# A change to a kernel

A Trainium2 kernel in Tile for eight cores. Each change is traced through the code before it is run; then its result is given, and at the end why.

## The inputs

From the reference program:

~~~python
kernel_name = 'mk_seq_preln_d1_jaxref_r8_53ecdb'
~~~

The reference program's inputs, by name, type and shape, before any split over the cores:

~~~text
L0_attn_input_states: bfloat16 [2, 512, 512]
L0_attn_in_proj_w: bfloat16 [18560, 512]
L0_attn_conv_w: bfloat16 [10240, 1, 4]
L0_attn_conv_b: bfloat16 [10240]
L0_attn_dt_bias: bfloat16 [128]
L0_attn_A_log: bfloat16 [128]
L0_attn_D: bfloat16 [128]
L0_attn_norm_w: bfloat16 [8192]
L0_attn_out_w: bfloat16 [512, 8192]
L0_ffn_w1: bfloat16 [1376, 512]
L0_ffn_w3: bfloat16 [1376, 512]
L0_ffn_w2: bfloat16 [512, 1376]
L0_ffn_lora_A1: bfloat16 [16, 512]
L0_ffn_lora_B1: bfloat16 [1376, 16]
L0_ffn_lora_A3: bfloat16 [16, 512]
L0_ffn_lora_B3: bfloat16 [1376, 16]
L0_ffn_lora_A2: bfloat16 [16, 1376]
L0_ffn_lora_B2: bfloat16 [512, 16]
~~~

## The kernel

This version passes the check below.

~~~python
import concourse.bass as bass
from concourse import mybir
from concourse.masks import make_identity
AF = mybir.ActivationFunctionType
ALU = mybir.AluOpType
BF = mybir.dt.bfloat16
F32 = mybir.dt.float32
GROUP = [list(range(8))]
ALL = ("core_a", "core_b", "hbm")
EPS = 1e-5
def input_shard_spec():
    return {
        "L0_attn_dt_bias": (ALL,),
        "L0_attn_A_log": (ALL,),
        "L0_attn_D": (ALL,),
        "L0_attn_norm_w": (ALL,),
        "L0_attn_out_w": (None, ALL),
    }
def kernel(tc, ins, outs):
    nc = tc.nc
    ins = {k: v[:] for k, v in ins.items()}
    V, S, G, PE, SY = nc.vector, nc.scalar, nc.gpsimd, nc.tensor, nc.sync
    x = ins["L0_attn_input_states"]
    w_in = ins["L0_attn_in_proj_w"]
    conv_w = ins["L0_attn_conv_w"]
    conv_b = ins["L0_attn_conv_b"]
    out = outs[0]
    pid = nc.partition_id()
    with (
        tc.sbuf_pool(name="const", bufs=1) as cp,
        tc.sbuf_pool(name="work", bufs=2) as wp,
        tc.psum_pool(name="psum", bufs=1) as pp,
    ):
        def one(name):
            return pp.tile([128, 512], F32, tag="one", bufs=4, name=name)
        def big(name):
            return pp.tile([128, 1024], F32, tag="big", bufs=2, name=name)
        S.preload_act_table_set("natural_log_exp_and_others")
        x_sb = cp.tile([128, 8, 512], BF, name="x_sb", tag="xp")
        xr = x.rearrange("b (a p) f -> p (b a) f", p=128)
        wdtT = cp.tile([128, 4, 16], BF, name="wdtT")
        wbcT = cp.tile([128, 4, 256], BF, name="wbcT")
        wxT = cp.tile([128, 4, 1024], BF, name="wxT", tag="wx")
        wgT = cp.tile([128, 4, 1024], BF, name="wgT", tag="wg")
        wdn = cp.tile([16, 512], BF, name="wdn")
        owT = cp.tile([128, 8, 512], BF, name="owT")
        cw = cp.tile([128, 10, 4], BF, name="cw")
        alog = cp.tile([128, 16], BF, name="alog")
        dtb = cp.tile([128, 16], BF, name="dtb")
        dsk = cp.tile([128, 16], BF, name="dsk")
        cbb = cp.tile([128, 10], BF, name="cbb")
        nw = cp.tile([128, 8], BF, name="nw")
        def load_x(q):
            SY.dma_start(out=x_sb[:, 2 * q:2 * q + 2, :], in_=xr[:, 2 * q:2 * q + 2, :])
        def load_wx(q):
            SY.dma_start_transpose(out=wxT[:, :, 512 * q:512 * q + 512],
                                   in_=w_in[bass.ds(8192 + pid * 1024 + 512 * q, 512), :])
        SY.dma_start(out=x_sb[:, 0, :], in_=xr[:, 0, :])
        SY.dma_start(out=x_sb[:, 1, :], in_=xr[:, 1, :])
        load_x(1)
        load_wx(0)
        load_x(2)
        load_x(3)
        load_wx(1)
        ident = cp.tile([128, 128], BF, name="ident")
        make_identity(nc, ident[:])
        ones = cp.tile([128, 128], BF, name="ones")
        V.memset(ones[:], 1.0)
        mhalf = cp.tile([128, 8], F32, name="mhalf")
        V.memset(mhalf[:], -0.5)
        epsc = cp.tile([128, 1], F32, name="epsc")
        V.memset(epsc[:], EPS)
        tri = cp.tile([128, 128], BF, name="tri")
        G.affine_select(out=tri[:], in_=ones[:], compare_op=ALU.is_ge, fill=0.0, base=0,
                        pattern=[[1, 128]], channel_multiplier=-1)
        tgt = cp.tile([128, 128], BF, name="tgt")
        G.affine_select(out=tgt[:], in_=ones[:], compare_op=ALU.is_gt, fill=0.0, base=0,
                        pattern=[[-1, 128]], channel_multiplier=1)
        G.dma_start(out=wdn[:], in_=w_in[bass.ds(18432 + pid * 16, 16), :])
        for hh in range(2):
            G.dma_start(out=cw[:, 8 + hh, :], in_=conv_w[bass.ds(8192 + 1024 * hh + pid * 128, 128), 0, :])
        G.dma_start(out=cw[:, 0:8, :],
                    in_=conv_w[bass.ds(pid * 1024, 1024), 0, :].rearrange("(j p) k -> p j k", p=128))
        G.dma_start(out=dtb[:], in_=ins["L0_attn_dt_bias"].unsqueeze(0).to_broadcast([128, 16]))
        G.dma_start(out=alog[:], in_=ins["L0_attn_A_log"].unsqueeze(0).to_broadcast([128, 16]))
        for q in range(2):
            SY.dma_start_transpose(out=wbcT[:, :, 128 * q:128 * q + 128],
                                   in_=w_in[bass.ds(16384 + 1024 * q + pid * 128, 128), :])
        SY.dma_start(out=cbb[:, 0:8], in_=conv_b[bass.ds(pid * 1024, 1024)].rearrange("(j p) -> p j", p=128))
        for hh in range(2):
            SY.dma_start(out=cbb[:, 8 + hh:9 + hh], in_=conv_b[bass.ds(8192 + 1024 * hh + pid * 128, 128)].unsqueeze(1))
        SY.dma_start(out=nw[:], in_=ins["L0_attn_norm_w"].rearrange("(j p) -> p j", p=128))
        SY.dma_start(out=dsk[:], in_=ins["L0_attn_D"].unsqueeze(0).to_broadcast([128, 16]))
        SY.dma_start_transpose(out=wgT[:], in_=w_in[bass.ds(pid * 1024, 1024), :])
        SY.dma_start_transpose(out=owT[:], in_=ins["L0_attn_out_w"])
        w1T = cp.tile([128, 4, 1376], BF, name="w1T")
        w3T = cp.tile([128, 4, 1376], BF, name="w3T")
        aT = cp.tile([128, 4, 64], BF, name="aT")
        a2T = cp.tile([128, 11, 16], BF, name="a2T")
        bnat = cp.tile([128, 11, 64], BF, name="bnat")
        b2nat = cp.tile([128, 4, 16], BF, name="b2nat")
        SEG = [[0, 1, 2, 3], [4, 5, 6], [7]]
        xown = [cp.tile([16 * len(sg), 512], BF, name=f"xown{z}") for z, sg in enumerate(SEG)]
        sel = cp.tile([128, 4, 64], BF, name="sel")
        def load_ffn_a():
            SY.dma_start_transpose(out=w1T[:], in_=ins["L0_ffn_w1"])
            SY.dma_start_transpose(out=w3T[:], in_=ins["L0_ffn_w3"])
            SY.dma_start_transpose(out=aT[:, :, 0:16], in_=ins["L0_ffn_lora_A1"])
            SY.dma_start_transpose(out=aT[:, :, 32:48], in_=ins["L0_ffn_lora_A3"])
            SY.dma_start_transpose(out=a2T[:, 0:10, :], in_=ins["L0_ffn_lora_A2"][:, 0:1280])
            SY.dma_start_transpose(out=a2T[:, 10:11, :], in_=ins["L0_ffn_lora_A2"][:, 1248:1376])
            G.memset(a2T[0:32, 10, :], 0.0)
        def load_ffn_b():
            w2T = cp.tile([128, 11, 512], BF, name="w2T", tag="w2")
            SY.dma_start_transpose(out=w2T[:, 0:10, :], in_=ins["L0_ffn_w2"][:, 0:1280])
            SY.dma_start_transpose(out=w2T[:, 10:11, :], in_=ins["L0_ffn_w2"][:, 1248:1376])
            G.memset(w2T[0:32, 10, :], 0.0)
            for c0, nm in ((0, "L0_ffn_lora_B1"), (32, "L0_ffn_lora_B3")):
                SY.dma_start(out=bnat[:, 0:10, c0:c0 + 16], in_=ins[nm][0:1280, :].rearrange("(t p) r -> p t r", p=128))
                SY.dma_start(out=bnat[:, 10, c0:c0 + 16], in_=ins[nm][1248:1376, :])
            SY.dma_start(out=b2nat[:], in_=ins["L0_ffn_lora_B2"].rearrange("(t p) r -> p t r", p=128))
            for z, sg in enumerate(SEG):
                for e, i in enumerate(sg):
                    b, c = divmod(i, 4)
                    SY.dma_start(out=xown[z][16 * e:16 * e + 16, :], in_=x[b, bass.ds(128 * c + pid * 16, 16), :])
            return w2T
        rx = cp.tile([128, 3, 2048], BF, name="rx", tag="w2")
        zero = cp.tile([128, 512], BF, name="zero", tag="mine0")
        V.memset(zero[:], 0.0)
        rx2 = cp.tile([128, 2048], BF, name="rx2", tag="part0")
        trix = rx[:, 0, :].rearrange("p (t h) -> p t h", h=16)
        diag = cp.tile([128, 24, 128], BF, name="diag")
        V.memset(aT[:], 0.0)
        V.memset(bnat[:], 0.0)
        G.memset(sel[:], 0.0)
        for c in range(4):
            G.tensor_copy(sel[:, c, 16 * c:16 * c + 16], ident[:, 0:16])
            for r in range(1, 8):
                G.tensor_tensor(sel[:, c, 16 * c:16 * c + 16], sel[:, c, 16 * c:16 * c + 16],
                                ident[:, 16 * r:16 * r + 16], ALU.add)
        cwf = cp.tile([128, 40], F32, name="cwf")
        cbf = cp.tile([128, 10], F32, name="cbf")
        nwf = cp.tile([128, 8], F32, name="nwf")
        xnT = cp.tile([128, 4, 1024], BF, name="xnT", tag="xnT")
        mv = cp.tile([128, 8, 2], F32, name="mv")
        rs = cp.tile([128, 8], F32, name="rs")
        def ln1(q):
            sl = slice(2 * q, 2 * q + 2)
            sts = []
            for i in (2 * q, 2 * q + 1):
                st = wp.tile([128, 6], F32, name="st")
                V.bn_stats(out=st[:], in_=x_sb[:, i, :])
                sts.append(st)
            for i, st in zip((2 * q, 2 * q + 1), sts):
                V.bn_aggr(out=mv[:, i, :], in_=st[:])
            S.activation(rs[:, sl], mv[:, sl, 1], AF.Ln, bias=epsc[:, 0:1])
            S.activation(rs[:, sl], rs[:, sl], AF.Exp, scale=-0.5)
        def ln1b(q):
            xn = wp.tile([128, 2, 512], BF, name="xn", tag="xdt")
            for z, i in enumerate((2 * q, 2 * q + 1)):
                V.tensor_scalar(xn[:, z, :], x_sb[:, i, :], mv[:, i, 0:1], rs[:, i:i + 1], ALU.subtract, ALU.mult)
            for z, i in enumerate((2 * q, 2 * q + 1)):
                pt = pp.tile([128, 1024], BF, tag="one", bufs=4, name="ptx")
                for k in range(4):
                    PE.transpose(pt[:, 128 * k:128 * k + 128], xn[:, z, 128 * k:128 * k + 128], ident[:])
                S.copy(xnT[:, :, 128 * i:128 * i + 128], pt[:, 0:512].rearrange("p (k t) -> p k t", k=4))
        E_ = mybir.EngineType
        region = tc.manual_schedule(engines={E_.PE, E_.DVE, E_.Activation, E_.Pool})
        region.__enter__()
        pre = [cp.tile([128, 10, 516], BF, name=f"pre{b}", tag=f"pre{b}") for b in range(2)]
        for b in range(2):
            V.memset(pre[b][:, :, 0:3], 0.0)
        G.tensor_copy(cwf[:], cw[:].rearrange("p j k -> p (j k)"))
        for j in range(32, 40):
            G.tensor_scalar(diag[:, j - 16, :], ident[:], cwf[:, j:j + 1], None, ALU.mult)
        G.tensor_copy(cbf[:], cbb[:])
        G.tensor_copy(nwf[:], nw[:])
        for j in range(8):
            for k in (2, 3):
                G.tensor_scalar(diag[:, 2 * j + k - 2, :], ident[:], cwf[:, 4 * j + k:4 * j + k + 1], None, ALU.mult)
        pw = one("pwarm")
        for i in range(13):
            PE.matmul(pw[:], ones[:], zero[:], start=True, stop=True)
        ln1(0)
        ln1(1)
        ln1b(0)
        ln1b(1)
        ptd = pp.tile([128, 1024], BF, tag="one", bufs=4, name="ptd")
        for k in range(4):
            PE.transpose(ptd[:, 16 * k:16 * k + 16], wdn[:, 128 * k:128 * k + 128], ident[0:16, 0:16])
        S.copy(wdtT[:].rearrange("p k h -> p (k h)"), ptd[:, 0:64])
        def proj(b, j, act=False):
            ps = one("pproj")
            for k in range(4):
                lhsT = wxT[:, k, 128 * j:128 * j + 128] if j < 8 else wbcT[:, k, 128 * (j - 8):128 * (j - 7)]
                PE.matmul(ps[:], lhsT, xnT[:, k, 512 * b:512 * b + 512], start=(k == 0), stop=(k == 3))
            if act:
                S.copy(pre[b][:, j, 3:515], ps[:])
            else:
                V.tensor_copy(pre[b][:, j, 3:515], ps[:])
        ln1(2)
        ln1(3)
        proj(0, 0)
        proj(0, 1)
        proj(0, 2)
        proj(0, 3)
        ln1b(2)
        ln1b(3)
        pdt = one("pdt")
        proj(0, 4, True)
        V.tensor_copy(trix, tri[:].unsqueeze(2).to_broadcast([128, 128, 16]))
        for i in range(8):
            for k in range(4):
                PE.matmul(pdt[:, 16 * i:16 * i + 16], xnT[:, k, 128 * i:128 * i + 128], wdtT[:, k, :],
                          start=(k == 0), stop=(k == 3))
        v = cp.tile([128, 8, 16], F32, name="v")
        na = cp.tile([128, 8, 16], F32, name="na")
        dt = cp.tile([128, 8, 16], F32, name="dt")
        dtbf = cp.tile([128, 8, 16], BF, name="dtbf")
        aexp = cp.tile([128, 16], F32, name="aexp")
        dA = cp.tile([128, 8, 16], F32, name="dA")
        dAh = cp.tile([128, 8, 16], BF, name="dAh")
        dAl = cp.tile([128, 8, 16], BF, name="dAl")
        S.activation(aexp[:], alog[:], AF.Exp)
        V.tensor_tensor(v[:], pdt[:, 0:128].rearrange("p (c h) -> p c h", c=8),
                        dtb[:].unsqueeze(1).to_broadcast([128, 8, 16]), ALU.add)
        V.scalar_tensor_tensor(na[:], v[:], -1.0, v[:], ALU.mult, ALU.min)
        S.activation(na[:], na[:], AF.Exp)
        S.activation(na[:], na[:], AF.Ln, bias=1.0)
        V.scalar_tensor_tensor(dt[:], v[:], 0.0, na[:], ALU.max, ALU.add)
        V.scalar_tensor_tensor(dA[:], dt[:], -1.0, aexp[:].unsqueeze(1).to_broadcast([128, 8, 16]),
                               ALU.mult, ALU.mult)
        V.tensor_copy(dAh[:], dA[:])
        dec = cp.tile([128, 3, 128], F32, name="dec")
        ecum = dec[:, 0, :].rearrange("p (c h) -> p c h", c=8)
        wst = cp.tile([128, 8, 16], BF, name="wst")
        cdec = cp.tile([128, 8, 16], BF, name="cdec")
        def decays():
            pcu = one("pcu")
            for m, lt in enumerate((tri, tgt, ones)):
                for z, d in enumerate((dAh, dAl)):
                    PE.matmul(pcu[:, 128 * m:128 * m + 128], lt[:], d[:].rearrange("p c h -> p (c h)"),
                              start=(z == 0), stop=(z == 1))
            S.activation(dec[:].rearrange("p m f -> p (m f)"), pcu[:, 0:384], AF.Exp)
        def decays2():
            V.tensor_tensor(wst[:], dec[:, 1, :].rearrange("p (c h) -> p c h", c=8), dt[:], ALU.mult)
            V.tensor_copy(cdec[:], dec[:, 2, :].rearrange("p (c h) -> p c h", c=8))
        L = cp.tile([128, 8, 16, 128], BF, name="L")
        Rs = {}
        def mk_R(c):
            R = (rx2[:] if c % 3 == 2 else rx[:, 1 + c % 3, :]).rearrange("p (t h) -> p t h", h=16)
            eng = G if c in (4, 7) else V
            eng.tensor_tensor(R, trix, dAh[:, c, :].unsqueeze(1).to_broadcast([128, 128, 16]), ALU.mult)
            Rs[c] = R
        def diff(c, q):
            R = Rs[c]
            pd = one("pd")
            PE.matmul(pd[:], tgt[:], R[:, 32 * q:32 * q + 32, :].rearrange("p t h -> p (t h)"),
                      start=True, stop=True)
            S.activation(L[:, c, :, 32 * q:32 * q + 32].rearrange("p h t -> p t h"),
                         pd[:].rearrange("p (t h) -> p t h", h=16), AF.Exp)
        bT = cp.tile([64, 11, 128], BF, name="bT")
        b2T = cp.tile([16, 512], BF, name="b2T")
        st_ = {}
        tc_ = {}
        def conv_t(b, j, pool=False):
            if j == 0:
                tc_[b] = cp.tile([128, 8, 512], BF, name=f"ct{b}", tag=("xp", "wx")[b])
            t1 = wp.tile([128, 512], BF, name="t1", tag="xw")
            if pool:
                G.tensor_scalar(t1[:], pre[b][:, j, 1:513], cwf[:, 4 * j + 1:4 * j + 2], None, ALU.mult)
            else:
                S.activation(t1[:], pre[b][:, j, 1:513], AF.Copy, scale=cwf[:, 4 * j + 1:4 * j + 2])
            V.tensor_scalar(tc_[b][:, j, :], pre[b][:, j, 0:512], cwf[:, 4 * j:4 * j + 1], cbf[:, j:j + 1],
                            ALU.mult, ALU.add)
            V.tensor_tensor(tc_[b][:, j, :], tc_[b][:, j, :], t1[:], ALU.add)
        def conv_bc(b):
            for m, nm in ((0, "BT"), (1, "CT")):
                t = cp.tile([128, 512], BF, name=f"{nm}{b}")
                ps = one("pbc")
                for k in range(4):
                    PE.matmul(ps[:], diag[:, 16 + 4 * m + k, :], pre[b][:, 8 + m, k:k + 512],
                              start=(k == 0), stop=(k == 3))
                S.activation(t[:], ps[:], AF.Silu, bias=cbf[:, 8 + m:9 + m])
                st_[nm, b] = t
        def bc2(b):
            bn = cp.tile([128, 4, 128], BF, name=f"Bn{b}")
            gm = cp.tile([128, 4, 128], BF, name=f"gm{b}")
            BT, CT = st_["BT", b], st_["CT", b]
            pt = pp.tile([128, 1024], BF, tag="one", bufs=4, name="ptb")
            for c in range(4):
                PE.transpose(pt[:, 128 * c:128 * c + 128], BT[:, 128 * c:128 * c + 128], ident[:])
            V.tensor_copy(bn[:].rearrange("p c n -> p (c n)"), pt[:, 0:512])
            pG = one("pG")
            for c in range(4):
                tsl = slice(128 * c, 128 * c + 128)
                PE.matmul(pG[:, tsl], BT[:, tsl], CT[:, tsl], start=True, stop=True)
            V.tensor_tensor(gm[:], pG[:].rearrange("p (c t) -> p c t", c=4),
                            tri[:].unsqueeze(1).to_broadcast([128, 4, 128]), ALU.mult)
            st_["Bn", b], st_["gm", b] = bn, gm
        def conv_x(i):
            b, c = divmod(i, 4)
            xt = wp.tile([128, 64, 16], BF, name="xt", bufs=2)
            for hf in range(2):
                ps = one("pcv")
                for jj in range(4):
                    j = 4 * hf + jj
                    o = ps[:, 128 * jj:128 * jj + 128]
                    PE.matmul(o, tc_[b][:, j, 128 * c:128 * c + 128], ident[:], start=(jj == 0), stop=False,
                              skip_group_check=True)
                    for k in (2, 3):
                        PE.matmul(o, pre[b][:, j, 128 * c + k:128 * c + k + 128], diag[:, 2 * j + k - 2, :],
                                  start=False, stop=(k == 3), skip_group_check=True)
                S.activation(xt[:, :, 8 * hf:8 * hf + 8].rearrange("p q h -> p h q"),
                             ps[:].rearrange("p (h q) -> p h q", h=8), AF.Silu)
            st_["xt", i] = xt
        def gate(i, hf):
            if hf == 0:
                st_["sg", i] = wp.tile([128, 1024], BF, name="sg", bufs=3)
            sg = st_["sg", i]
            ps = one("pg")
            for k in range(4):
                PE.matmul(ps[:], xnT[:, k, 128 * i:128 * i + 128], wgT[:, k, 512 * hf:512 * hf + 512],
                          start=(k == 0), stop=(k == 3))
            S.activation(sg[:, 512 * hf:512 * hf + 512], ps[:], AF.Silu)
        def hb(ap):
            return ap.unsqueeze(1).to_broadcast([128, 64, 16])
        def h3(ap):
            return ap.rearrange("p (h q) -> p h q", h=16)
        def prep_v(i):
            b, c = divmod(i, 4)
            V.tensor_tensor(L[:, i], L[:, i], st_["gm", b][:, c, :].unsqueeze(1).to_broadcast([128, 16, 128]),
                            ALU.mult)
            xdt = wp.tile([128, 64, 16], BF, name="xdt")
            V.tensor_tensor(xdt[:], st_["xt", i][:], hb(dtbf[:, i, :]), ALU.mult)
            st_["xdt", i] = xdt
        def prep_g(i):
            xt = st_["xt", i]
            if i % 4 < 3:
                xw = wp.tile([128, 64, 16], BF, name="xw")
                (V if i == 0 else G).tensor_tensor(xw[:], xt[:], hb(wst[:, i, :]), ALU.mult)
                st_["xw", i] = xw
            xd = wp.tile([128, 16, 64], BF, name="xd")
            G.tensor_tensor(xd[:], xt[:].rearrange("p q h -> p h q"),
                            dsk[:].unsqueeze(2).to_broadcast([128, 16, 64]), ALU.mult)
            st_["xd", i] = xd
        def core_pe(i):
            b, c = divmod(i, 4)
            tsl = slice(128 * c, 128 * c + 128)
            if c > 0:
                if c < 3:
                    st_["sn", i] = wp.tile([128, 1024], BF, name="sn")
                    G.tensor_tensor(h3(st_["sn", i][:]), h3(st_["S", b][:]),
                                    cdec[:, i, :].unsqueeze(2).to_broadcast([128, 16, 64]), ALU.mult)
                pi = big("pi")
                for hf in range(2):
                    PE.matmul(pi[:, 512 * hf:512 * hf + 512], st_["CT", b][:, tsl],
                              st_["S", b][:, 512 * hf:512 * hf + 512], start=True, stop=True)
                z = wp.tile([128, 1024], BF, name="z", bufs=1)
                V.tensor_tensor(h3(z[:]), h3(pi[:]), ecum[:, i, :].unsqueeze(2).to_broadcast([128, 16, 64]), ALU.mult)
                st_["z", i] = z
            py = big("py")
            M, xdt = L[:, i], st_["xdt", i]
            for h in range(16):
                PE.matmul(py[:, 64 * h:64 * h + 64], M[:, h, :], xdt[:, :, h], start=True, stop=True)
            xd = st_["xd", i][:].rearrange("p h q -> p (h q)")
            if c > 0:
                V.tensor_tensor(st_["z", i][:], st_["z", i][:], xd, ALU.add)
                xd = st_["z", i][:]
            y = L[:, i, 0:8, :].rearrange("p h t -> p (h t)")
            V.tensor_tensor(y, py[:], xd, ALU.add)
            V.tensor_tensor(y, y, st_["sg", i][:], ALU.mult)
            st_["g", i] = y
            if c < 3:
                sn = st_["sn", i] if c > 0 else wp.tile([128, 1024], BF, name="sn")
                for hf in range(2):
                    ps = one("pst")
                    PE.matmul(ps[:], st_["Bn", b][:, c, :],
                              st_["xw", i][:, :, 8 * hf:8 * hf + 8].rearrange("p q h -> p h q"),
                              start=True, stop=True)
                    hs = slice(512 * hf, 512 * hf + 512)
                    if c > 0:
                        V.tensor_tensor(sn[:, hs], ps[:], sn[:, hs], ALU.add)
                    else:
                        S.copy(sn[:, hs], ps[:])
                st_["S", b] = sn
        def tr_g(i):
            g = st_["g", i]
            ss = wp.tile([128, 2], F32, name="ss")
            pt = pp.tile([128, 1024], BF, tag="one", bufs=4, name="ptg")
            for j in range(8):
                PE.transpose(pt[:, 128 * j:128 * j + 128], g[:, 128 * j:128 * j + 128], ident[:])
            gT = L[:, i, 8:16, :].rearrange("p h t -> p (h t)")
            S.copy(gT, pt[:])
            S.activation(st_["sg", i][:], g, AF.Square, accum_out=ss[:, 0:1])
            V.tensor_scalar(ss[:, 1:2], ss[:, 0:1], 1.0 / 1024, EPS, ALU.mult, ALU.add)
            G.tensor_tensor(ss[:, 1:2], ss[:, 1:2], mhalf[:, 0:1], ALU.pow)
            st_["gT", i], st_["ss", i] = gT, ss
        def outproj(i):
            b, c = divmod(i, 4)
            gT, ss = st_["gT", i], st_["ss", i]
            po = one("po")
            for j in range(8):
                PE.matmul(po[:], gT[:, 128 * j:128 * j + 128], owT[:, j, :], start=(j == 0), stop=(j == 7))
            if i == 4:
                part[1] = cp.tile([128, 4, 512], BF, name="part1", tag="xp")
            S.activation(part[b][:, c, :], po[:], AF.Copy, scale=ss[:, 1:2])
        part = [cp.tile([128, 4, 512], BF, name="part0", tag="part0"), None]
        recv, every = {}, {}
        mine = [cp.tile([16 * len(sg), 512], BF, name=f"mine{z}", tag=f"mine{z}") for z, sg in enumerate(SEG)]
        def exchange(z):
            b, n = SEG[z][0] // 4, len(SEG[z])
            c0 = SEG[z][0] % 4
            if z == 0:
                st_["recv"] = cp.tile([128, 8, 512], BF, name="recv", tag="pre0")
            recv[z] = st_["recv"][:, SEG[z][0]:SEG[z][0] + n, :]
            with tc.collective(replica_groups=GROUP, shared_outs=[recv[z]], sems=1) as cc:
                (rsem,) = cc.sems
                inc = cc.remote_dma_broadcast_einops(recv[z], part[b][:, c0:c0 + n, :], remote_sem=rsem,
                                                     rearrange="R (S a) c f -> S (R a) c f", sizes={"S": 8})
                cc.wait_inc(rsem, inc, acquire=[recv[z]])
        def lora_prep():
            pt = pp.tile([128, 1024], BF, tag="one", bufs=4, name="ptl")
            for t in range(8):
                PE.transpose(pt[0:64, 128 * t:128 * t + 128], bnat[:, t, :], ident[:])
            V.tensor_copy(bT[:, 0:8, :].rearrange("p t f -> p (t f)"), pt[0:64, :])
            pt = pp.tile([128, 1024], BF, tag="one", bufs=4, name="ptl")
            for t in range(3):
                PE.transpose(pt[0:64, 128 * t:128 * t + 128], bnat[:, 8 + t, :], ident[:])
            for t in range(4):
                PE.transpose(pt[0:16, 384 + 128 * t:512 + 128 * t], b2nat[:, t, :], ident[:])
            V.tensor_copy(bT[:, 8:11, :].rearrange("p t f -> p (t f)"), pt[0:64, 0:384])
            V.tensor_scalar(b2T[:], pt[0:16, 384:896], 2.0, None, ALU.mult)
        def ffn_a1(z):
            n = len(SEG[z])
            N = 16 * n
            ps = one("pr")
            PE.matmul(ps[0:N, :], ident[0:N, 0:N], xown[z][:], start=True, stop=False)
            for c in range(n):
                PE.matmul(ps[0:N, :], sel[:, c, 0:N], recv[z][:, c, :], start=False, stop=(c == n - 1))
            x1 = wp.tile([N, 512], F32, name="x1")
            st = wp.tile([N, 6], F32, name="st2")
            m2 = wp.tile([N, 4], F32, name="m2")
            V.bn_stats(out=st[:], in_=ps[0:N, :])
            V.bn_aggr(out=m2[:, 0:2], in_=st[:])
            V.tensor_scalar(m2[:, 2:3], m2[:, 1:2], EPS, None, ALU.add)
            G.tensor_tensor(m2[:, 3:4], m2[:, 2:3], mhalf[0:N, 0:1], ALU.pow)
            S.copy(x1[:], ps[0:N, :])
            xn = wp.tile([N, 512], BF, name="xn2", bufs=1)
            V.tensor_scalar(xn[:], ps[0:N, :], m2[:, 0:1], m2[:, 3:4], ALU.subtract, ALU.mult)
            st_["xn2", z], st_["x1", z] = xn, x1
        def ffn_a2(z):
            N = 16 * len(SEG[z])
            xn = st_["xn2", z]
            pt = pp.tile([128, 1024], BF, tag="one", bufs=4, name="pt2")
            for k in range(4):
                PE.transpose(pt[:, N * k:N * k + N], xn[:, 128 * k:128 * k + 128], ident[0:N, 0:N])
            xT = wp.tile([128, 4, N], BF, name="xT2")
            st_["xT", z] = xT
            V.tensor_copy(xT[:].rearrange("p k t -> p (k t)"), pt[:, 0:4 * N])
        def ffn_low(z):
            N = 16 * len(SEG[z])
            xT = st_["xT", z]
            pl = one("pl")
            for k in range(4):
                PE.matmul(pl[0:64, 0:N], aT[:, k, :], xT[:, k, :], start=(k == 0), stop=(k == 3))
            low = wp.tile([64, N], BF, name="low")
            V.tensor_scalar(low[:], pl[0:64, 0:N], 2.0, None, ALU.mult)
            st_["low", z] = low
            st_["gT2", z] = wp.tile([128, 11, N], BF, name="gT2")
        def ffn_h(z, g0, g1):
            N = 16 * len(SEG[z])
            xT, low, gT = st_["xT", z], st_["low", z], st_["gT2", z]
            n = g1 - g0
            ph = {}
            for nm, wT, r0 in (("h1", w1T, 0), ("h3", w3T, 32)):
                ph[nm] = one("p" + nm)
                for t in range(g0, g1):
                    f0 = 128 * t if t < 10 else 1248
                    o = ph[nm][:, N * (t - g0):N * (t - g0) + N]
                    for k in range(4):
                        PE.matmul(o, wT[:, k, f0:f0 + 128], xT[:, k, :], start=(k == 0 and t == g0), stop=False,
                                  skip_group_check=True)
                for t in range(g0, g1):
                    o = ph[nm][:, N * (t - g0):N * (t - g0) + N]
                    PE.matmul(o, bT[r0:r0 + 16, t, :], low[r0:r0 + 16, :], start=False, stop=True,
                              skip_group_check=True)
            sl = wp.tile([128, 8 * N], BF, name="sl", bufs=1)
            S.activation(sl[:, 0:n * N], ph["h1"][:, 0:n * N], AF.Silu)
            V.tensor_tensor(gT[:, g0:g1, :].rearrange("p t f -> p (t f)"), ph["h3"][:, 0:n * N],
                            sl[:, 0:n * N], ALU.mult)
        def ffn_w2(z, g0, g1):
            N = 16 * len(SEG[z])
            gT = st_["gT2", z]
            if g0 == 0:
                st_["pb", z] = one("p2")
            pb = st_["pb", z]
            pl2 = pb[0:16, 4 * N:5 * N]
            for t in range(g0, g1):
                for k in range(4):
                    PE.matmul(pb[:, N * k:N * k + N], w2T[:, t, 128 * k:128 * k + 128], gT[:, t, :],
                              start=(t == 0 and k == 0), stop=False, skip_group_check=True)
                PE.matmul(pl2, a2T[:, t, :], gT[:, t, :], start=False, stop=(t == 10), skip_group_check=True)
        def ffn_out(z):
            N = 16 * len(SEG[z])
            pb, x1 = st_["pb", z], st_["x1", z]
            low2 = wp.tile([16, N], BF, name="low2")
            V.tensor_copy(low2[:], pb[0:16, 4 * N:5 * N])
            for k in range(4):
                PE.matmul(pb[:, N * k:N * k + N], b2T[:, 128 * k:128 * k + 128], low2[:], start=False, stop=True,
                          skip_group_check=True)
            yT = wp.tile([128, 4 * N], BF, name="yT", tag="sl", bufs=1)
            V.tensor_copy(yT[:], pb[:, 0:4 * N])
            pt = pp.tile([128, 1024], BF, tag="one", bufs=4, name="pto")
            for k in range(4):
                PE.transpose(pt[0:N, 128 * k:128 * k + 128], yT[:, N * k:N * k + N], ident[:])
            V.tensor_tensor(mine[z][:], pt[0:N, 0:512], x1[:], ALU.add)
        def gather(z):
            N = 16 * len(SEG[z])
            every[z] = cp.tile([N, 8, 512], BF, name=f"every{z}", tag=("wg", "wx", "xnT")[z])
            with tc.collective(replica_groups=GROUP, shared_outs=[every[z][:]], sems=1) as cc:
                (rsem,) = cc.sems
                inc = cc.remote_dma_broadcast_einops(every[z][:], mine[z][:], remote_sem=rsem,
                                                     repeat="R p f -> S p R f")
                cc.wait_inc(rsem, inc, acquire=[every[z][:]])
            for e, i in enumerate(SEG[z]):
                b, c = divmod(i, 4)
                SY.dma_start(out=out[b, 128 * c:128 * c + 128, :].rearrange("(r a) f -> a r f", r=8),
                             in_=every[z][16 * e:16 * e + 16, :, :])
        mk_R(0)
        proj(0, 5, True)
        proj(0, 6, True)
        proj(0, 7)
        V.tensor_tensor(dAl[:], dA[:], dAh[:], ALU.subtract)
        mk_R(1)
        order = [(0, j) for j in (8, 9)] + [(1, j) for j in range(10)]
        ts = [(0, j) for j in range(8)]
        conv_t(*ts.pop(0), pool=True)
        conv_t(*ts.pop(0), pool=True)
        for c in range(8):
            for q in range(4):
                diff(c, q)
                if q % 2 == 1 and order:
                    b, j = order.pop(0)
                    proj(b, j, act=(c >= 3 and q == 1))
                if q == 2 and ts and c >= 1:
                    conv_t(*ts.pop(0), pool=(c not in (3, 5)))
            if c + 3 < 8:
                mk_R(c + 3)
            if c == 0:
                decays()
                mk_R(2)
                V.tensor_copy(dtbf[:], dt[:])
            if c == 1:
                decays2()
            if c >= 4:
                for j in (2 * c - 8, 2 * c - 7):
                    V.tensor_scalar(owT[:, j, :], owT[:, j, :], nwf[:, j:j + 1], None, ALU.mult)
        while ts:
            conv_t(*ts.pop(0))
        region.__exit__(None, None, None)
        load_ffn_a()
        w2T = load_ffn_b()
        conv_bc(0)
        conv_x(0)
        bc2(0)
        gate(0, 0)
        prep_g(0)
        prep_v(0)
        gate(0, 1)
        for i in range(8):
            core_pe(i)
            if i < 7:
                if i == 2:
                    conv_bc(1)
                conv_x(i + 1)
                if i == 2:
                    bc2(1)
                prep_g(i + 1)
                prep_v(i + 1)
                gate(i + 1, 0)
                if i < 2:
                    for j in range(4 * i, 4 * i + 4):
                        conv_t(1, j)
                tr_g(i)
                if i == 5:
                    ffn_a2(0)
                gate(i + 1, 1)
                outproj(i)
                if i == 3:
                    exchange(0)
                    lora_prep()
                if i == 4:
                    ffn_a1(0)
                if i == 5:
                    ffn_low(0)
                if i == 6:
                    exchange(1)
            else:
                tail = tc.manual_schedule(engines={E_.PE})
                tail.__enter__()
                ffn_h(0, 0, 8)
                tr_g(i)
                ffn_h(0, 8, 11)
                ffn_a1(1)
                outproj(i)
                exchange(2)
        ffn_w2(0, 0, 11)
        ffn_a2(1)
        ffn_low(1)
        ffn_out(0)
        gather(0)
        ffn_h(1, 0, 6)
        ffn_h(1, 6, 11)
        ffn_a1(2)
        ffn_w2(1, 0, 11)
        ffn_out(1)
        gather(1)
        ffn_a2(2)
        ffn_low(2)
        ffn_h(2, 0, 6)
        ffn_h(2, 6, 11)
        ffn_w2(2, 0, 6)
        ffn_w2(2, 6, 11)
        ffn_out(2)
        gather(2)
        tail.__exit__(None, None, None)
~~~

## The check

Each version is built for the chip and then run in the instruction-level simulator with its race detector on. The run must end, and the outputs must be finite and agree with the reference within bounds. A version can fail by a data race, a semaphore race, a deadlock, NaN or inf, wrong values, a read of memory that it has not written, or a refusal by the build. The simulator fills memory that was never written with NaN and refuses most reads of bytes that still belong to an earlier tile. Tile gives a tile its slot at its first write; tiles of one tag take their slots in the order in which the code first writes them, while other ready work may be reordered; a deadlock over slots is found when the kernel is built. The race detector takes semaphore waits and drains, with what follows from them, as order. Queue order serves between TensorE's matmuls and transposes, except in the row-tile case below; on another engine it does not order a compute instruction's write after an earlier compute instruction's read, whatever the distance. It also counts as data races, when nothing orders them, two engines on one PSUM bank and 32-partition quadrant, reads included; two matmuls from different row tiles of one tiling mode into one bank and quadrant; and two Pool instructions in which different Q7 cores both read or both write the same 16 partitions, the cores being counted from each operand's start partition. A wait on an engine's compute instruction covers its earlier compute instructions. Most reads of SBUF or PSUM bytes last written under another tensor's name are refused, padding included.

## Change 1, to the kernel above

~~~diff
--- before.py
+++ after.py
@@ -132,12 +132,6 @@
         diag = cp.tile([128, 24, 128], BF, name="diag")
         V.memset(aT[:], 0.0)
         V.memset(bnat[:], 0.0)
-        G.memset(sel[:], 0.0)
-        for c in range(4):
-            G.tensor_copy(sel[:, c, 16 * c:16 * c + 16], ident[:, 0:16])
-            for r in range(1, 8):
-                G.tensor_tensor(sel[:, c, 16 * c:16 * c + 16], sel[:, c, 16 * c:16 * c + 16],
-                                ident[:, 16 * r:16 * r + 16], ALU.add)
         cwf = cp.tile([128, 40], F32, name="cwf")
         cbf = cp.tile([128, 10], F32, name="cbf")
         nwf = cp.tile([128, 8], F32, name="nwf")
@@ -500,7 +494,9 @@
                 for k in range(4):
                     PE.matmul(pb[:, N * k:N * k + N], w2T[:, t, 128 * k:128 * k + 128], gT[:, t, :],
                               start=(t == 0 and k == 0), stop=False, skip_group_check=True)
-                PE.matmul(pl2, a2T[:, t, :], gT[:, t, :], start=False, stop=(t == 10), skip_group_check=True)
+            if g1 == 11:
+                for t in range(11):
+                    PE.matmul(pl2, a2T[:, t, :], gT[:, t, :], start=False, stop=(t == 10), skip_group_check=True)
         def ffn_out(z):
             N = 16 * len(SEG[z])
             pb, x1 = st_["pb", z], st_["x1", z]
@@ -535,15 +531,13 @@
         mk_R(1)
         order = [(0, j) for j in (8, 9)] + [(1, j) for j in range(10)]
         ts = [(0, j) for j in range(8)]
-        conv_t(*ts.pop(0), pool=True)
-        conv_t(*ts.pop(0), pool=True)
         for c in range(8):
             for q in range(4):
                 diff(c, q)
                 if q % 2 == 1 and order:
                     b, j = order.pop(0)
                     proj(b, j, act=(c >= 3 and q == 1))
-                if q == 2 and ts and c >= 1:
+                if ts and ((q == 2 and c >= 1) or (q == 0 and c in (2, 5))):
                     conv_t(*ts.pop(0), pool=(c not in (3, 5)))
             if c + 3 < 8:
                 mk_R(c + 3)
@@ -561,6 +555,12 @@
         region.__exit__(None, None, None)
         load_ffn_a()
         w2T = load_ffn_b()
+        G.memset(sel[:], 0.0)
+        G.tensor_copy(sel[:, 0, 0:16], ident[:, 0:16])
+        for r in range(1, 8):
+            G.tensor_tensor(sel[:, 0, 0:16], sel[:, 0, 0:16], ident[:, 16 * r:16 * r + 16], ALU.add)
+        for c in range(1, 4):
+            G.tensor_copy(sel[:, c, 16 * c:16 * c + 16], sel[:, 0, 0:16])
         conv_bc(0)
         conv_x(0)
         bc2(0)
@@ -568,7 +568,7 @@
         prep_g(0)
         prep_v(0)
         gate(0, 1)
-        for i in range(8):
+        for i in range(7):
             core_pe(i)
             if i < 7:
                 if i == 2:
@@ -596,32 +596,31 @@
                     ffn_low(0)
                 if i == 6:
                     exchange(1)
-            else:
-                tail = tc.manual_schedule(engines={E_.PE})
-                tail.__enter__()
-                ffn_h(0, 0, 8)
-                tr_g(i)
-                ffn_h(0, 8, 11)
-                ffn_a1(1)
-                outproj(i)
-                exchange(2)
-        ffn_w2(0, 0, 11)
+        tail = tc.manual_schedule(engines={E_.PE, E_.DVE, E_.Activation})
+        tail.__enter__()
+        core_pe(7)
+        ffn_h(0, 0, 8)
+        tr_g(7)
+        ffn_a1(1)
+        outproj(7)
+        exchange(2)
         ffn_a2(1)
         ffn_low(1)
+        ffn_h(0, 8, 11)
+        ffn_h(1, 0, 6)
+        ffn_a1(2)
+        ffn_h(1, 6, 11)
+        ffn_w2(0, 0, 11)
         ffn_out(0)
         gather(0)
-        ffn_h(1, 0, 6)
-        ffn_h(1, 6, 11)
-        ffn_a1(2)
-        ffn_w2(1, 0, 11)
-        ffn_out(1)
-        gather(1)
         ffn_a2(2)
         ffn_low(2)
         ffn_h(2, 0, 6)
         ffn_h(2, 6, 11)
-        ffn_w2(2, 0, 6)
-        ffn_w2(2, 6, 11)
+        ffn_w2(1, 0, 11)
+        ffn_w2(2, 0, 11)
+        ffn_out(1)
+        gather(1)
         ffn_out(2)
         gather(2)
         tail.__exit__(None, None, None)
~~~

### Trace

**Step 1. The hunks, in order.**
- The `sel` construction is removed from the prologue (SBUF tile `sel`, Pool).
- In `ffn_w2`, the eleven `pl2` matmuls move into a loop of their own under `if g1 == 11` (bank of `p2`, columns 4N..5N).
- The two early `conv_t` calls go, and the condition in the c/q loop changes (tags `xp` and `xw`, Pool/ACT/DVE).
- `sel` is rebuilt after `load_ffn_b()` with fewer Pool instructions.
- The loop becomes `range(7)`. Iteration 7 moves into the tail, and the tail region now names PE, DVE and Activation.
- The tail order changes. `ffn_a1(2)`, `ffn_h(1, ...)` and `ffn_h(0, 8, 11)` move relative to `ffn_out(0)`; `ffn_w2(2, 0, 11)` becomes one call; `ffn_out(1)` and `gather(1)` come late (tags `one`, `x1`, `xn2`, `m2`, `sl`, `gT2`).

**Step 2. Does the rebuilt `sel` hold the same values before its first read?** The memset clears all of `sel`. `sel[:, 0, 0:16]` takes ident columns 0:16, then adds slices r=1..7, and c=1..3 copy the result to columns 16c..16c+16. The old code gave the same matrix for each c. The first reader is `ffn_a1(0)`, at i=4, written later under the same name. The Pool instructions cover all 128 partitions from 0, so each Q7 core meets only its own 16 partitions, and Tile orders the dependences. The values agree.

**Step 3. Does the `pl2` loop still accumulate correctly?** With N=64, the first matmul, (t=0, k=0), has start=True. By the Trainium skill's PSUM page this clears the bits of the whole 2 KiB bank in the quadrants written, here all four. `pl2` is `pb[0:16, 256:320]`, columns that no `pb` k-slice (0..255) touches. Its bits are therefore clear when t=0 of the new loop runs, so t=0 overwrites and t=1..10 add. No later start=True falls in that bank. Every call now passes (0, 11), so the branch runs once per z and gT2 is complete by then.

**Step 4. Are all eight `conv_t(0, j)` still issued?** By hand: c=1 q2 takes j=0; c=2 q0 and q2 take j=1, 2; c=3 q2 takes j=3; c=4 takes j=4; c=5 q0 and q2 take j=5, 6; c=6 q2 takes j=7. c=7 finds `ts` empty. `tc_[0]` is allocated at j=0 and its `xp` slot comes from `x_sb`, whose last read is in `ln1b(3)`, earlier. `pre[0]` rows 0..7 come from `proj(0, 0..7)`, all before the loop. `t1` turns over in two `xw` slots, and each is freed by the add in the same `conv_t`. No cycle appears here.

**Step 5. Does moving iteration 7 lose an input?** At i=6 the body still runs `conv_x(7)`, `prep_g(7)`, `prep_v(7)`, both gates of 7 and `exchange(1)`. `core_pe(7)`, `tr_g(7)` and `outproj(7)` then run in order in the tail, and `exchange(2)` follows them. Nothing is read before it is written.

**Step 6. Which work tiles live across the new tail order?** Pool `work` has bufs=2. `xn2` has bufs=1: `ffn_a1(2)` writes the third `xn2` after `ffn_a2(1)` has consumed the second, so that tag is free in time. `m2` and `st2` of z=0 end in `ffn_a1(0)`. `gT2` of z=2 is first written in `ffn_h(2, 0, 6)`, after `ffn_w2(0, 0, 11)` has read gT2 of z=0. `low` and `xT2` of z=0 end in `ffn_h(0, 8, 11)`, which precedes `ffn_a2(2)`. `x1` remains.

**Step 7. Does `x1` fit in two slots?** The line is `x1 = wp.tile([N, 512], F32, name="x1")`, with no bufs argument, so it has two slots. First writes are `S.copy(x1[:], ps[0:N, :])` in `ffn_a1(0)` (slot 0, at i=4), in `ffn_a1(1)` (slot 1, early tail) and in `ffn_a1(2)` (slot 0 or 1, whichever is free).
The last read of x1 for z is in `ffn_out(z)`: `V.tensor_tensor(mine[z][:], pt[0:N, 0:512], x1[:], ALU.add)`.
The old order was `ffn_out(0)`, `gather(0)`, ..., `ffn_a1(2)`, so x1(0) was free for the third tile.
The new order is `ffn_h(1, 0, 6)`, `ffn_a1(2)`, `ffn_h(1, 6, 11)`, `ffn_w2(0, 0, 11)`, `ffn_out(0)`. At `ffn_a1(2)` both x1(0) and x1(1) are still unread, so the copy waits for the read in `ffn_out(0)`.

**Step 8. Can `ffn_out(0)` run while that copy waits?** The region is `tc.manual_schedule(engines={E_.PE, E_.DVE, E_.Activation})`, taken to fix the written order on those engines.
- ACT stands at the x1(2) copy. Behind it is the Silu of `ffn_h(1, 6, 11)`, `S.activation(sl[:, 0:n * N], ph["h1"]..., AF.Silu)`.
- DVE: the x1(2)-independent instructions of `ffn_a1(2)` go through. Next is `V.tensor_tensor(gT[:, g0:g1, :]..., ph["h3"]..., sl[:, 0:n * N], ALU.mult)` of `ffn_h(1, 6, 11)`. It needs that Silu.
- The DVE instructions of `ffn_out(0)`, among them the add that reads x1(0), are written after this multiply on DVE.

The chain is: x1(2) copy (ACT) → waits for x1(0) release → add in `ffn_out(0)` (DVE) → behind gT multiply (DVE) → needs Silu (ACT) → behind x1(2) copy (ACT). That closes a cycle. The scheduler cannot lift the add above the multiply, nor the Silu above the copy, because both engines are in the region.

**Step 9. Could the slot come from elsewhere?** x1(1) is released only by `ffn_out(1)`, later still. No other tile carries tag `x1`, and no argument widens it. The diff leaves `ffn_a1` alone. The old region named only PE, and its order had `ffn_out(0)` first, so neither half of the cycle existed.

**Step 10. Remaining places.** `sl` and `yT` share one buffer. The yT write of `ffn_out(0)` follows the multiply that reads `sl` on DVE, and its transposes precede `ffn_h(2, 0, 6)` on PE, so that tag is sound by itself. At `ffn_out(1)`, p2(1), p2(2) and `pto` hold three of the four `one` slots, which suffices. `every0..2` take `wg`, `wx` and `xnT`, whose last readers are at or before the gates and `conv_x` of 7.

**Step 11. Weighing.** The `sel`, `pl2`, `conv_t` and iteration-7 changes check out. The third `x1` wants a slot held by a reader that the fixed DVE and ACT orders place behind it. This follows from printed lines on every schedule and concerns slots, so the forecast is that the build meets it as a deadlock before any value is computed. The residual doubt is the exact strictness of the manual region.

Verdict before the run: it deadlocks (chance of passing: 5 in 100).

### Result

The version deadlocked.

~~~text
concourse.bass_interp.DeadlockException: Deadlock detected!
Tile x1_1892 (needed by I-1899, InstTensorCopy from kernel.py::442) is waiting for a slot of tag 'x1' (without tag= or offset=, a tile's tag is its name) of pool 'work' (bufs=2); all of that tag's slots are held by x1_1380, x1_1750.
If the tiles on a line above must be live at the same time, raise bufs= for their tag or give some of them another tag.
Core 0, ins I-1901, InstTensorScalarPtr from kernel.py::444 deadlocked waiting for instruction I-1899, InstTensorCopy from kernel.py::442 to complete in instruction I-1901
Core 0, ins I-1955, InstActivation from kernel.py::483 deadlocked waiting for instruction I-1899, InstTensorCopy from kernel.py::442 to start in instruction I-1955
Core 0, ins I-1956, InstTensorTensor from kernel.py::484 deadlocked waiting for instruction I-1955, InstActivation from kernel.py::483 to complete in instruction I-1956
Core 0, ins I-1956, InstTensorTensor from kernel.py::484 deadlocked waiting for instruction I-1901, InstTensorScalarPtr from kernel.py::444 to start in instruction I-1956
Core 0, ins I-2014, InstTensorCopy from kernel.py::504 deadlocked waiting for instruction I-1956, InstTensorTensor from kernel.py::484 to start in instruction I-2014
Core 0, ins I-2015, InstMatmult from kernel.py::506 deadlocked waiting for instruction I-2014, InstTensorCopy from kernel.py::504 to complete in instruction I-2015
Core 0, ins I-2016, InstMatmult from kernel.py::506 deadlocked waiting for instruction I-2014, InstTensorCopy from kernel.py::504 to complete in instruction I-2016
Core 0, ins I-2016, InstMatmult from kernel.py::506 deadlocked waiting for instruction I-2015, InstMatmult from kernel.py::506 to start in instruction I-2016
Core 0, ins I-2017, InstMatmult from kernel.py::506 deadlo
~~~

## Trying a fix

Steps 7 and 8 found it: I-1899 at line 442 is the third `x1` copy, both slots are held by x1_1380 and x1_1750, and I-1955 and I-1956 are the Silu and multiply behind it. The repair lends `ffn_a1(2)` an idle `xw` slot of equal size.

~~~diff
--- before.py
+++ after.py
@@ -433,5 +433,5 @@
             for c in range(n):
                 PE.matmul(ps[0:N, :], sel[:, c, 0:N], recv[z][:, c, :], start=False, stop=(c == n - 1))
-            x1 = wp.tile([N, 512], F32, name="x1")
+            x1 = wp.tile([N, 512], F32, name="x1", tag=("x1", "x1", "xw")[z])
             st = wp.tile([N, 6], F32, name="st2")
             m2 = wp.tile([N, 4], F32, name="m2")
~~~

The last `xw` tile is written for chunk 6 and read in `core_pe(6)`, before the tail, so the third copy no longer waits for `ffn_out(0)`. Both tiles take 2048 bytes per partition, so SBUF does not grow. The tail's `one`, `sl`, `xn2` and `gT2` tiles, recounted in the new order, close no second cycle. What remains is a race or wait among the reordered collectives that the deadlock hid. Chance of passing: 85 in 100.

The patched version passed the check.

The run confirms that the third `x1` no longer closes a cycle, and no second fault showed. The try's "reordered collectives" is wrong: `exchange(2)`, `gather(0)`, `gather(1)` and `gather(2)` keep their order among themselves, and only the compute around them moved. The patched version was not run on a chip. This is a cure. The two `x1` slots stay, all of the change's order stays, and no buffer is added. What it gives up is independence: the third `x1` now relies on the `xw` tiles being finished before the tail. The printed code shows no other tag to mend.

## Why change 1 failed

The deciding rule comes from the message: a tile whose tag has no free slot waits for a release. It becomes a deadlock when the releasing read itself waits, through data, another slot or an engine's fixed order, for the write that needs the slot. One link is longer than the trace has it: `V.tensor_scalar(xn[:], ...)` also waits for the copy, likely because both read one PSUM bank.

Before the change `ffn_out(0)` stood before `ffn_a1(2)`, and the tail region held only PE in written order.

On a chip. The build stops while the instructions are being ordered, so no program exists and nothing reaches a chip.

The trace in hindsight. The forecast was right, with the right cause. Steps 7 and 8 decided it.

Step 8 is false in "the x1(2)-independent instructions of `ffn_a1(2)` go through". `V.tensor_scalar(xn[:], ...)` does not touch x1, yet the message has it wait for the copy to complete. DVE therefore stops one instruction earlier than traced, and the cycle still holds.

Step 1 is false where `ffn_h(0, 8, 11)` is said to "move relative to `ffn_out(0)`": it stands before `ffn_out(0)` in both versions.

The result settles step 11's doubt about "the exact strictness of the manual region": ACT and DVE are held in written order. The patched version keeps that order and passes, so removing the wait for the slot is enough to break the cycle.

To carry over. When a stage is moved ahead of an earlier stage's last reader, count the live tiles of every tag it allocates against bufs. Where they exceed it, follow whether a dependence or a manual schedule now holds the releasing reader behind the waiting write.
